# A change to a kernel

A Trainium2 kernel in raw Bass. Each change is traced through the code before it is run; then its result is given, and at the end why.

## The inputs

From the reference program:

~~~python
kernel_name = 'mk_macaron_d1_jaxref_r4_07f131'
~~~

The reference program's inputs, by name, type and shape:

~~~text
L0_attn_x: float32 [4, 1024, 256]
L0_attn_ln1_w: float32 [256]
L0_attn_ln2_w: float32 [256]
L0_attn_wq: float32 [256, 256]
L0_attn_wk: float32 [256, 256]
L0_attn_wv: float32 [256, 256]
L0_attn_wo: float32 [256, 256]
L0_attn_wi: float32 [256, 16]
L0_attn_bi: float32 [16]
L0_attn_wf: float32 [256, 16]
L0_attn_bf: float32 [16]
L0_attn_w_gate: float32 [256, 704]
L0_attn_w_up: float32 [256, 704]
L0_attn_w_down: float32 [704, 256]
L0_ffn_gate_W: float32 [8, 256]
L0_ffn_gate_b: float32 [8]
L0_ffn_wi_W: float32 [1024, 256]
L0_ffn_wi_b: float32 [1024]
L0_ffn_wo_W: float32 [256, 1024]
L0_ffn_wo_b: float32 [256]
L0_ffn_lora_A: float32 [8, 4, 256]
L0_ffn_lora_B: float32 [8, 1024, 4]
~~~

## The kernel

This version passes the check below. Parts that the changes do not touch are left out, as marked.

~~~python
import numpy as np
import concourse.bass as bass
import concourse.mybir as mybir
from concourse.alu_op_type import AluOpType as ALU
P = 128
N_SEQ, SEQ, D = 4, 1024, 256
TILES = 4
BLOCK = TILES * P
BLOCKS = N_SEQ * SEQ // BLOCK
DC = D // P
F = 1024
FT = F // P
E, R = 8, 4
ER = E * R
GW = E + ER
H, HD = 16, 16
# ... lines 17 to 19 left out
IT = -(-I // P)
KI = D + 2 * H
QUAD = 4
NQ = H // QUAD
SLOTS = 6
STACK = SLOTS * HD
# ... lines 26 to 30 left out
class Signal:
    def __init__(self, sem, per, step=1):
        self.sem, self.per, self.step = sem, per, step
# ... lines 34 to 57 stand in the diff
        if steps:
            yield steps
def build(nc, a, out):
    from contextlib import ExitStack
    ctx = ExitStack()
    with ctx:
        def sb(name, shape, dt=F32):
            return ctx.enter_context(nc.sbuf_tensor(name, shape, dt))
        def sig(name, per=1, step=1):
            return Signal(ctx.enter_context(nc.semaphore(name)), per, step)
        ident = sb("ident", [P, P])
# ... lines 69 to 89 left out
        ln2 = sb("ln2", [P, DC])
# ... lines 91 to 109 left out
        fT = narrow[0:H].rearrange("h (j t) -> h j t", j=TILES)
# ... lines 111 to 119 left out
        hn = sb("hn", [P, TILES, D])
        hT_h, hT_l = pair("hT", [P, DC, BLOCK])
# ... lines 122 to 131 left out
        decay = sb("decay", [P, TILES * H + DC * TILES])
# ... lines 133 to 148 left out
        psum = [ctx.enter_context(nc.psum_tensor(f"bank{n}", [P, 512], F32)) for n in range(8)]
        T, U, A = psum[0:2], psum[2:4], psum[4:8]
        parts_d = nc.dram_tensor("parts_scratch", (2, 3, H, HD, BLOCK), BF16).ap()
        f_d = nc.dram_tensor("f_scratch", (TILES, NQ, QUAD * P), F32).ap()
        s_const = sig("const_loaded", 1, 16)
        s_early = [sig(f"early_loaded{n}", 1, 16) for n in range(5)]
        s_early_hi, s_early_lo = sig("early_hi"), sig("early_lo")
        s_late = [sig(f"late_loaded{n}", 1, 16) for n in range(2)]
        s_late_hi, s_late_lo = sig("late_hi"), sig("late_lo")
        s_setup = sig("setup_done")
        n_setup = 7
        s_xin = sig("x_loaded", 1, 16)
        s_xout = sig("x_stored", 1, 16)
        f_stats, f_mean, f_var = sig("f_stats", TILES), sig("f_mean", 6), sig("f_var")
        f_rstd, f_xn, f_xb = sig("f_rstd"), sig("f_xn", TILES), sig("f_xb")
# ... lines 164 to 170 stand in the diff
        a_tr, a_hh, a_hl = sig("a_tr", 2 * DC), sig("a_hh", 2 * DC), sig("a_hl", 2 * DC)
        a_q, a_q32 = sig("a_q", DC), sig("a_q32", DC)
        a_pa, a_r1, a_pb, a_pc = sig("a_pa", 2 * DC), sig("a_r1", 2 * DC), sig("a_pb", 2 * DC), sig("a_pc", 2 * DC)
        a_kv, a_k32, a_g, a_clip = sig("a_kv", 2 * TILES), sig("a_k32", TILES), sig("a_g", TILES), sig("a_clip", TILES)
        a_i, a_tf, a_v, a_f = sig("a_i", TILES), sig("a_tf", TILES), sig("a_v", TILES), sig("a_f", TILES)
        a_kT, a_fT, a_fTs, a_cum = sig("a_kT", DC), sig("a_fT"), sig("a_fTs", 2), sig("a_cum", TILES)
        a_dT, a_dec = sig("a_dT"), sig("a_dec")
        d_parts = sig("d_parts", 2 * 3 * DC, 16)
        d_f = sig("d_f", NQ, 16)
        d_stack = sig("d_stack", 3 * 2 * SLOTS, 16)
        d_fb = [sig(f"d_fb{n}", TILES, 16) for n in range(NQ)]
        a_D, a_S, a_P, a_wv, a_O = (sig(n, TILES * NQ) for n in ("a_D", "a_S", "a_P", "a_wv", "a_O"))
        a_oi, a_t1, a_o, a_den, a_y = sig("a_oi", TILES), sig("a_t1", TILES), sig("a_o", TILES), sig("a_den", 3 * TILES), sig("a_y", TILES)
        a_state, a_cm, a_cb = sig("a_state", TILES), sig("a_cm", TILES), sig("a_cb", 2 * TILES + 2)
        a_yT, a_yh, a_yl, a_wo, a_x2 = (sig(n, TILES) for n in ("a_yT", "a_yh", "a_yl", "a_wo", "a_x2"))
        a_gu, a_th, a_m1, a_m, a_mh, a_ml, a_md = sig("a_gu", 2 * IT), sig("a_th", IT), sig("a_m1", IT), sig("a_m", IT), sig("a_mh", IT), sig("a_ml", IT), sig("a_md", IT)
        a_x3 = sig("a_x3", TILES)
        woT = a["wo"].rearrange("(c p) n -> p c n", p=P)
        half_ft = FT // 2
        early = [(z, a["wi"][0:P], wi_h[:, 0], wi_l[:, 0]), (xc, a["wi"][P:D], wi_h[:, 1], wi_l[:, 1]),
# ... lines 191 to 198 left out
        late = [(rows_of("wq"), wq_h, wq_l, ln1, 1.0), (rows_of("wkv"), wkv_h, wkv_l, ln1, 1.0),
# ... lines 200 to 204 left out
        def late_stage(n):
            hi = late[n][1]
            rows, c, cols = hi.shape
            return arena[0:rows, n % 2, 0:c * cols].rearrange("p (c n) -> p c n", c=c)
        consts = [(ident[:], a["ident"]), (ident4[:], a["ident4"]), (headmask[:], a["headmask"]),
# ... lines 210 to 213 left out
                  (gate_bias[:], a["gate_bias"].partition_broadcast(P)),
                  (ln1[:], a["ln1"]), (ln2[:], a["ln2"])]
        def flat(ap):
# ... lines 217 to 245 stand in the diff
            def load_x(b):
                sp.dma_start(x_in[:], a["x"][bass.ds(b, 1)].rearrange("a j p d -> p (a j) d")).then_inc(s_xin.sem, 16)
            sp.dma_start(x_in[:], a["x"][0].rearrange("j p d -> p j d")).then_inc(s_xin.sem, 16)
            for n, (stage, src, hi, lo) in enumerate(early):
# ... lines 250 to 252 left out
                sp.dma_start(dst, src).then_inc(s_early[n].sem, 16)
                if n == 0:
                    for to, of in consts:
                        sp.dma_start(to, of).then_inc(s_const.sem, 16)
            for n, (src, hi, lo, _, _) in enumerate(late):
                sp.wait_ge(s_late_lo.sem, s_late_lo.at(0, late_count(n - 1) if n > 1 else 0))
                sp.dma_start(late_stage(n), src).then_inc(s_late[n % 2].sem, 16)
# ... lines 260 to 274 stand in the diff
                    sp.wait_ge(sem.sem, sem.at(b, DC * (u + 1)))
                    for m in range(DC):
                        sp.dma_start(parts_d[u, n, m * HH:(m + 1) * HH].rearrange("h e t -> (h e) t"), part[:, m]
# ... lines 278 to 284 stand in the diff
                sp.wait_ge(s_const.sem, s_const.at(len(consts), 0))
                sp.wait_ge(d_parts.sem, value)
                if j:
                    sp.wait_ge(a_S.sem, a_S.at(b, (j - 1) * NQ))
                else:
                    sp.wait_ge(a_S.sem, a_S.at(b - 1, TILES * NQ))
                tokens = slice(j * P, (j + 1 if j else 2) * P)
                to = slice(j % 2 * P, (j % 2 + 1 if j else 2) * P)
                for u, (dst, order) in enumerate(((qs, (0, 0, 1, 1, 0, 2)), (ks, (0, 1, 0, 1, 2, 0)))):
                    for slot, n in enumerate(order):
                        sp.dma_start(dst[slot * HD:(slot + 1) * HD, :, to],
                                     parts_d[u, n, :, :, tokens].rearrange("h e t -> e h t")).then_inc(d_stack.sem, 16)
            def load_f(b, u):
                j, g = divmod(u, NQ)
                value = held(sp, d_f.at(b, NQ))
                sp.wait_ge(s_const.sem, s_const.at(len(consts), 0))
                sp.wait_ge(d_f.sem, value)
                sp.wait_ge(a_P.sem, a_P.at(b, u - NQ + 1))
# ... lines 303 to 320 stand in the diff
            nc.gpsimd.memset(minus_half[:], -0.5).then_inc(s_setup.sem, 1)
            def stats(run, b, first, k):
                if isinstance(run, int) and run == 0:
# ... lines 324 to 326 left out
            def normal(run, b, first, k):
                pool.wait_ge(f_xn.sem, f_xn.at(run, TILES))
                x = x_in if first else x_out
                bias = half_wo_b[:].unsqueeze(1).to_broadcast([P, TILES, D])
                nc.gpsimd.tensor_tensor(x[:], x[:], bias, ALU.add).then_inc(f_xb.sem, 1)
            def tr(run, b, first, k):
# ... lines 333 to 344 left out
            def split(b, u):
                for m in range(DC):
                    n = DC * u + m
                    pool.wait_ge(a_pb.sem, a_pb.at(b, n + 1))
                    nc.gpsimd.tensor_tensor(pc[:, m], r1[:, m], pb[:, m], ALU.subtract).then_inc(a_pc.sem, 1)
            def mix(b, u):
# ... lines 351 to 359 left out
                nc.gpsimd.tensor_tensor(wv[:, heads], vp[:, j, heads], w, ALU.mult).then_inc(a_wv.sem, 1)
            def aln2(b, k):
# ... lines 362 to 365 left out
                nc.gpsimd.tensor_tensor(xc[:], xc[:], z[:], ALU.add).then_inc(a_xx.sem, 1)
            def gu(b, i):
                rows = P if i < IT - 1 else last_rows
                pool.wait_ge(a_mh.sem, a_mh.at(b, i + 1))
                if i > 1:
                    pool.wait_ge(a_md.sem, a_md.at(b, i - 1))
# ... lines 372 to 378 stand in the diff
            nc.scalar.mul(half_wo_b[:], wo_b, 0.5).then_inc(s_setup.sem, 1)
            for n, (stage, src, hi, lo) in enumerate(early):
                act.wait_ge(s_early[n].sem, s_early[n].at(1, 0))
                nc.scalar.copy(flat(hi), flat(stage[0:hi.shape[0]])).then_inc(s_early_hi.sem, 1)
                if lo is None:
                    act.wait_ge(s_early_lo.sem, s_early_lo.at(n + 1, 0))
                    nc.scalar.copy(hi[LS:LS + 1], flat(stage[LS:LS + 1])).then_inc(s_early_hi.sem, 1)
            def late_hi(n):
                src, hi, lo, factors, const = late[n]
# ... lines 388 to 392 left out
            def tr(run, b, first, k):
                for c in range(DC):
                    act.wait_ge(f_tr.sem, f_tr.at(run, c + 1))
                    act.wait_ge(f_up.sem, f_up.at(run - 1, FT))
                    nc.scalar.copy(xT_h[:, c], T[c][:]).then_inc(f_xh.sem, 1)
            def lora(run, b, first, k):
                act.wait_ge(f_uT.sem, f_uT.at(run, 1))
                nc.scalar.copy(u_st[0:2 * ER], T[1][0:2 * ER]).then_inc(f_uh.sem, 1)
                act.wait_ge(f_ul.sem, f_ul.at(run - 1, 1))
                nc.scalar.copy(u_hi.bitcast(F32R), T[1][2 * ER:LS]).then_inc(f_uh.sem, 1)
            def relu(run, b, first, f):
                act.wait_ge(f_up.sem, f_up.at(run, f + 1))
                act.wait_ge(f_dn.sem, f_dn.at(run, f - 1))
                nc.scalar.activation(r_h[:, f % 2], U[f % 2][:], ACT.Relu).then_inc(f_rh.sem, 1)
            def atr(b, k):
# ... lines 408 to 417 stand in the diff
                    act.wait_ge(a_tr.sem, a_tr.at(b, DC + c + 1))
                    act.wait_ge(a_kv.sem, a_kv.at(b, 2 * TILES))
                    nc.scalar.copy(hT_h[:, c], A[c][:]).then_inc(a_hh.sem, 1)
            def q(b, m):
                act.wait_ge(a_q.sem, a_q.at(b, m + 1))
                act.wait_ge(a_oi.sem, a_oi.at(b - 1, TILES))
                nc.scalar.copy(q32[:, m], A[2 + m][:]).then_inc(a_q32.sem, 1)
                act.wait_ge(d_parts.sem, d_parts.at(b - 1, 6 * DC))
                nc.scalar.copy(pa[:, m], A[2 + m][:]).then_inc(a_pa.sem, 1)
                second_part(b, m)
            def second_part(b, n):
                act.wait_ge(a_r1.sem, a_r1.at(b, n + 1))
                nc.scalar.copy(pb[:, n % DC], r1[:, n % DC]).then_inc(a_pb.sem, 1)
            def kv(b, j):
                act.wait_ge(a_kv.sem, a_kv.at(b, 2 * j + 1))
                act.wait_ge(a_state.sem, a_state.at(b - 1, TILES))
                nc.scalar.copy(k32[:, j], A[0][:, 0:D]).then_inc(a_k32.sem, 1)
# ... lines 435 to 438 left out
                nc.scalar.activation(fg[:, j], g32[:, j, H:2 * H], ACT.Tanh, scale=0.5).then_inc(a_tf.sem, 1)
            def kT(b, k):
                act.wait_ge(d_parts.sem, d_parts.at(b, 3 * DC))
# ... lines 442 to 447 stand in the diff
                act.wait_ge(a_fT.sem, a_fT.at(b, 1))
                act.wait_ge(d_f.sem, d_f.at(b - 1, NQ))
                src = A[0][0:H].rearrange("h (j t) -> h j t", j=TILES)
                nc.scalar.copy(fTz[:, :, 1:P], src[:, :, 1:P]).then_inc(a_fTs.sem, 1)
                nc.scalar.copy(fT[:], src).then_inc(a_fTs.sem, 1)
            def dec(b, k):
                act.wait_ge(a_dT.sem, a_dT.at(b, 1))
                act.wait_ge(a_cb.sem, a_cb.at(b, 0))
                nc.scalar.copy(decay[:], A[1][:, 0:TILES * H + DC * TILES]).then_inc(a_dec.sem, 1)
            def yT_(b, j):
                act.wait_ge(a_yT.sem, a_yT.at(b, j + 1))
# ... lines 459 to 462 left out
                nc.scalar.copy(flat(yT_h[:]), A[0][:, 0:D]).then_inc(a_yh.sem, 1)
            def gu(b, i):
                rows = P if i < IT - 1 else last_rows
                act.wait_ge(a_gu.sem, a_gu.at(b, 2 * i + 1))
                nc.scalar.activation(th[:rows], A[2][:rows], ACT.Tanh, scale=0.5).then_inc(a_th.sem, 1)
                act.wait_ge(a_m.sem, a_m.at(b, i + 1))
                if i > 1:
# ... lines 470 to 476 stand in the diff
            v.memset(cb[:], 0.0).then_inc(s_setup.sem, 1)
            v.memset(keep[:], 1.0).then_inc(s_setup.sem, 1)
# ... lines 479 to 481 left out
            def split_early():
                count = 0
                for n, (stage, src, hi, lo) in enumerate(early):
# ... lines 485 to 487 left out
                    if lo is not None:
                        v.tensor_tensor(flat(lo), s, flat(hi).bitcast(F32), ALU.subtract).then_inc(s_early_lo.sem, 1)
                        continue
                    v.tensor_tensor(hi[LS:LS2], s[LS:LS2], hi[LS:LS2].bitcast(F32), ALU.subtract).then_inc(s_early_lo.sem, 1)
                    v.tensor_tensor(hi[ER:2 * ER], s[ER:2 * ER], hi[ER:2 * ER].bitcast(F32), ALU.subtract
                                    ).then_inc(s_early_lo.sem, 1)
            def late_lo(n):
                src, hi, lo, factors, const = late[n]
                dve.wait_ge(s_late[n % 2].sem, s_late[n % 2].at(n // 2 + 1, 0))
                for c in range(hi.shape[1]):
                    dve.wait_ge(s_late_hi.sem, s_late_hi.at(late_count(n) + c + 1, 0))
                    v.scalar_tensor_tensor(lo[:, c], late_stage(n)[:, c], const if factors is None else factors[:, c:c + 1],
                                           hi[:, c].bitcast(F32), ALU.mult, ALU.subtract).then_inc(s_late_lo.sem, 1)
# ... lines 501 to 512 left out
            def stats(run, b, first, k):
# ... lines 514 to 524 left out
            def normal(run, b, first, k):
# ... lines 526 to 531 left out
            def tr(run, b, first, k):
# ... lines 533 to 535 left out
            def gate(run, b, first, k):
# ... lines 537 to 553 left out
                for n in range(3):
                    v.tensor_tensor(u_rep[:, :, n].rearrange("p j (e r) -> p j e r", e=E),
                                    routed[:, :, E:GW].rearrange("p j (e r) -> p j e r", e=E),
                                    onehot[:].unsqueeze(3).to_broadcast([P, TILES, E, R]), ALU.mult).then_inc(f_u.sem, 1)
            def lora(run, b, first, k):
                dve.wait_ge(f_uh.sem, f_uh.at(run, 2))
                v.tensor_tensor(u_st[2 * ER:LS], T[1][2 * ER:LS], u_hi, ALU.subtract).then_inc(f_ul.sem, 1)
            def relu(run, b, first, f):
                dve.wait_ge(f_rh.sem, f_rh.at(run, f + 1))
                dve.wait_ge(f_dn.sem, f_dn.at(run, f - 1))
                v.scalar_tensor_tensor(r_l[:, f % 2], U[f % 2][:], 0.0, r_h[:, f % 2].bitcast(F32), ALU.max, ALU.subtract
                                       ).then_inc(f_rl.sem, 1)
            def fin(run, b, first, k):
                dve.wait_ge(f_dn.sem, f_dn.at(run, FT))
                dve.wait_ge(f_xb.sem, f_xb.at(run, 1))
                if first:
                    dve.wait_ge(a_xc.sem, a_xc.at(b - 1, 1))
# ... lines 571 to 579 stand in the diff
                moments(a_st, a_mv, a_mean, b, 0, 1e-5)
                v.scalar_tensor_tensor(a_sm[:, 0], a_mv[:, 4], 0.25, a_mv[:, 5], ALU.mult, ALU.add).then_inc(a_small.sem, 1)
                v.tensor_scalar(a_sm[:, 5], a_mv[:, 2], 1.0 / D, None, ALU.mult).then_inc(a_small.sem, 1)
                dve.wait_ge(a_small.sem, a_small.at(b, 2))
                v.scalar_tensor_tensor(a_sm[:, 5], a_mv[:, 4], 0.25, a_sm[:, 5], ALU.mult, ALU.add).then_inc(a_small.sem, 1)
            def az(b, k):
                dve.wait_ge(a_pow.sem, a_pow.at(b, 1))
                dve.wait_ge(a_xx.sem, a_xx.at(b - 1, 1))
                v.tensor_tensor(a_sm[:, 3], a_sm[:, 1], a_sm[:, 1], ALU.mult).then_inc(a_small.sem, 1)
                for j in range(TILES):
                    v.tensor_scalar(z[:, j], x_mid[:, j], a_mv[:, 3, j:j + 1], a_sm[:, 1, j:j + 1], ALU.subtract, ALU.mult
                                    ).then_inc(a_z.sem, 1)
                dve.wait_ge(a_small.sem, a_small.at(b, 4))
                v.tensor_tensor(a_sm[:, 3], a_sm[:, 3], a_sm[:, 5], ALU.mult).then_inc(a_small.sem, 1)
                dve.wait_ge(a_small.sem, a_small.at(b, 5))
                v.tensor_scalar(a_sm[:, 0], a_sm[:, 3], 1e-6, None, ALU.add).then_inc(a_small.sem, 1)
            def anormal(b, k):
                dve.wait_ge(a_pow.sem, a_pow.at(b, 2))
                dve.wait_ge(a_tr.sem, a_tr.at(b, 0))
                for j in range(TILES):
                    dve.wait_ge(a_z.sem, a_z.at(b, j + 1))
                    v.tensor_scalar(hn[:, j], z[:, j], a_sm[:, 2, j:j + 1], None, ALU.mult).then_inc(a_h.sem, 1)
# ... lines 602 to 608 stand in the diff
                    v.tensor_tensor(hT_l[:, c], A[c][:], hT_h[:, c].bitcast(F32), ALU.subtract).then_inc(a_hl.sem, 1)
            def q(b, m):
                dve.wait_ge(a_pa.sem, a_pa.at(b, m + 1))
                dve.wait_ge(a_pc.sem, a_pc.at(b, 0))
                v.tensor_tensor(r1[:, m], A[2 + m][:], pa[:, m], ALU.subtract).then_inc(a_r1.sem, 1)
            def kv(b, j):
                dve.wait_ge(a_k32.sem, a_k32.at(b, j + 1))
                dve.wait_ge(a_tf.sem, a_tf.at(b, 0))
                v.tensor_tensor(g32[:, j], A[0][:, D:D + 2 * H], gate_bias[:], ALU.add).then_inc(a_g.sem, 1)
# ... lines 618 to 621 left out
                v.tensor_tensor(vp[:, j, :, 0:HD], A[1][:, 0:D].rearrange("p (h d) -> p h d", h=H),
                                vp[:, j, :, HD:HV].to_broadcast([P, H, HD]), ALU.mult).then_inc(a_v.sem, 1)
                dve.wait_ge(a_tf.sem, a_tf.at(b, j + 1))
                v.tensor_scalar(fg[:, j], fg[:, j], 0.5, 0.5, ALU.mult, ALU.add).then_inc(a_f.sem, 1)
            def kT(b, k):
                for m in range(DC):
                    dve.wait_ge(a_pa.sem, a_pa.at(b, DC + m + 1))
                    dve.wait_ge(a_pc.sem, a_pc.at(b, m + 1))
                    v.tensor_tensor(r1[:, m], A[2 + m][:], pa[:, m], ALU.subtract).then_inc(a_r1.sem, 1)
            def fT_(b, k):
# ... lines 632 to 635 left out
            def scan(b, u):
# ... lines 637 to 639 left out
            def score(b, u):
# ... lines 641 to 646 left out
            def carry(b, j):
# ... lines 648 to 667 left out
            def state(b, j):
# ... lines 669 to 676 left out
                if j == TILES - 1:
                    v.tensor_scalar(flat(cb[:]), flat(cb[:]), keep[:, 0:1], None, ALU.mult).then_inc(a_cb.sem, 1)
                    v.tensor_scalar(keep[:], keep[:], -1.0, 1.0, ALU.mult, ALU.add).then_inc(a_cb.sem, 1)
            def yT_(b, j):
                dve.wait_ge(a_yh.sem, a_yh.at(b, j + 1))
                v.tensor_tensor(flat(yT_l[:]), A[0][:, 0:D], flat(yT_h[:]).bitcast(F32), ALU.subtract).then_inc(a_yl.sem, 1)
            def wo(b, j):
                dve.wait_ge(a_wo.sem, a_wo.at(b, j + 1))
                v.tensor_tensor(z[:, j], A[0][:, D:2 * D], z[:, j], ALU.add).then_inc(a_x2.sem, 1)
                dve.wait_ge(a_x2.sem, a_x2.at(b, j + 1))
                v.bn_stats(a_st[:, j], z[:, j]).then_inc(a_stats.sem, 1)
            def aln2(b, k):
                dve.wait_ge(a_stats.sem, a_stats.at(b, 2 * TILES))
                even, odd = a_st[:, :, 1], a_st[:, :, 4]
                v.tensor_tensor(a_mv[:, 0], even, even, ALU.mult).then_inc(a_mean.sem, 1)
                v.tensor_tensor(a_mv[:, 1], odd, odd, ALU.mult).then_inc(a_mean.sem, 1)
                v.tensor_tensor(a_mv[:, 2], a_st[:, :, 2], a_st[:, :, 5], ALU.add).then_inc(a_mean.sem, 1)
                dve.wait_ge(a_mean.sem, a_mean.at(b, 8))
                v.tensor_tensor(a_mv[:, 3], a_mv[:, 0], a_mv[:, 1], ALU.add).then_inc(a_mean.sem, 1)
                dve.wait_ge(a_mean.sem, a_mean.at(b, 9))
# ... lines 697 to 702 stand in the diff
                for j in range(TILES):
                    v.tensor_scalar(hn[:, j], z[:, j], a_sm[:, 4, j:j + 1], None, ALU.mult).then_inc(a_h.sem, 1)
            def gu(b, i):
# ... lines 706 to 708 left out
                v.scalar_tensor_tensor(gm[:rows], th[:rows], 1.0, A[2][:rows], ALU.add, ALU.mult).then_inc(a_m1.sem, 1)
                dve.wait_ge(a_m1.sem, a_m1.at(b, i + 1))
                dve.wait_ge(a_gu.sem, a_gu.at(b, 2 * i + 2))
                v.tensor_tensor(gm[:rows], A[3][:rows], gm[:rows], ALU.mult).then_inc(a_m.sem, 1)
            def mfin(b, k):
                dve.wait_ge(a_md.sem, a_md.at(b, IT))
                dve.wait_ge(a_xx.sem, a_xx.at(b, 1))
                dve.wait_ge(s_xout.sem, s_xout.at(b, 0))
                for j in range(TILES):
                    v.tensor_tensor(x_out[:, j], A[j // 2][:, (j % 2) * D:(j % 2 + 1) * D], xc[:, j], ALU.add
# ... lines 719 to 729 stand in the diff
                (lh, ll), (rh, rl) = left, right
                nc.tensor.matmul(dst, lh, rh, start=first, stop=False, **more)
                yield
                nc.tensor.matmul(dst, ll, rh, start=False, stop=False, **more)
                yield
                return nc.tensor.matmul(dst, lh, rl, start=False, stop=last, **more)
# ... lines 736 to 742 stand in the diff
                        done = nc.tensor.transpose(T[c][:, j * P:(j + 1) * P], xn[:, j, c * P:(c + 1) * P], ident[:])
                        if j == TILES - 1:
                            done.then_inc(f_tr.sem, 1)
                        yield
            def gate(run, b, first, k):
                pe.wait_ge(f_x32.sem, f_x32.at(run, DC))
                for j in range(TILES):
                    for c in range(DC):
                        done = nc.tensor.matmul(T[0][:, j * GW:(j + 1) * GW], xT[:, c, j * P:(j + 1) * P], route_w[:, c],
# ... lines 752 to 755 left out
            def up(run, b, first, f):
                if isinstance(run, int) and run == 0 and f == 0:
                    pe.wait_ge(s_early_hi.sem, s_early_hi.at(len(early) + 1, 0))
                    pe.wait_ge(s_early_lo.sem, s_early_lo.at(n_early_lo, 0))
                pe.wait_ge(f_rl.sem, f_rl.at(run, f - 1))
# ... lines 761 to 765 left out
            def lora(run, b, first, k):
                pe.wait_ge(f_u.sem, f_u.at(run, 3))
                pe.wait_ge(f_xl.sem, f_xl.at(run, DC))
                for j in range(TILES):
                    done = nc.tensor.transpose(T[1][0:LS, j * P:(j + 1) * P], flat(u_rep[:, j]), ident[:])
                    if j == TILES - 1:
                        done.then_inc(f_uT.sem, 1)
                    yield
            def act_(run, b, first, f):
                pe.wait_ge(f_ul.sem, f_ul.at(run, 1))
                pe.wait_ge(f_uh.sem, f_uh.at(run, 1))
                nc.tensor.matmul(U[f % 2][:], lora_b[0:LS2, f * P:(f + 1) * P], u_st[0:LS2], start=False, stop=True
# ... lines 778 to 783 stand in the diff
                pe.wait_ge(f_rl.sem, f_rl.at(run, f + 1))
                for j in range(TILES):
                    t = slice(j * P, (j + 1) * P)
                    done = yield from product(T[j // 2][:, tiles(j)], (r_h[:, f % 2, t], r_l[:, f % 2, t]), (wo_h[:, f], wo_l[:, f]),
                                              f == 0 and j % 2 == 0, f == FT - 1, skip_group_check=True)
                    if j == TILES - 1:
# ... lines 790 to 800 stand in the diff
            def atr2(b, k):
                pe.wait_ge(a_x2.sem, a_x2.at(b, TILES))
                pe.wait_ge(a_cb.sem, a_cb.at(b, 2 * TILES))
                for c in range(DC):
                    for j in range(TILES):
                        pe.wait_ge(a_h.sem, a_h.at(b, TILES + j + 1))
                        done = nc.tensor.transpose(A[c][:, j * P:(j + 1) * P], hn[:, j, c * P:(c + 1) * P], ident[:])
                        if j == TILES - 1:
                            done.then_inc(a_tr.sem, 1)
                        yield
            def q(b, m):
                if isinstance(b, int) and b == 0 and m == 0:
                    pe.wait_ge(s_late_lo.sem, s_late_lo.at(late_count(len(late)), 0))
                pe.wait_ge(a_m.sem, a_m.at(b - 1, IT))
                cols = slice(m * P, (m + 1) * P)
                for c in range(DC):
                    pe.wait_ge(a_hl.sem, a_hl.at(b, c + 1))
                    done = yield from product(A[2 + m][:], (wq_h[:, c, cols], wq_l[:, c, cols]), (hT_h[:, c], hT_l[:, c]),
                                              c == 0, c == DC - 1)
                    if c == DC - 1:
# ... lines 821 to 831 stand in the diff
                    for c in range(DC):
                        done = yield from product(A[n][:, 0:hi_col - lo_col], (hT_h[:, c, t], hT_l[:, c, t]),
                                                  (wkv_h[:, c, lo_col:hi_col], wkv_l[:, c, lo_col:hi_col]), c == 0, c == DC - 1)
                        if c == DC - 1:
                            done.then_inc(a_kv.sem, 1)
                        yield
            def kT(b, k):
                pe.wait_ge(a_k32.sem, a_k32.at(b, TILES))
                for m in range(DC):
                    pe.wait_ge(a_r1.sem, a_r1.at(b, m + 1))
                    for j in range(TILES):
                        done = nc.tensor.transpose(A[2 + m][:, j * P:(j + 1) * P], k32[:, j, m * P:(m + 1) * P], ident[:])
                        if j == TILES - 1:
                            done.then_inc(a_kT.sem, 1)
                        yield
            def fT_(b, k):
                pe.wait_ge(a_f.sem, a_f.at(b, TILES))
                pe.wait_ge(a_g.sem, a_g.at(b, TILES))
                for j in range(TILES):
                    done = nc.tensor.transpose(A[0][0:H, j * P:(j + 1) * P], fg[:, j], ident[:])
                    if j == TILES - 1:
                        done.then_inc(a_fT.sem, 1)
                    yield
            def dec(b, k):
                value = held(pe, a_cum.at(b, TILES))
# ... lines 857 to 868 left out
            def score(b, u):
                j, g = divmod(u, NQ)
                pe.wait_ge(d_stack.sem, d_stack.at(b, 2 * SLOTS * max(j, 1)))
# ... lines 872 to 876 left out
                for n in range(QUAD):
# ... lines 878 to 881 left out
                    yield
            def mix(b, u):
# ... lines 884 to 889 left out
                for n in range(QUAD):
                    h = QUAD * g + n
                    done = nc.tensor.matmul(A[0][:, h * HV:(h + 1) * HV], pt[:, u % 2, n * P:(n + 1) * P], vp[:, j, h],
# ... lines 893 to 899 stand in the diff
                pe.wait_ge(a_cb.sem, a_cb.at(b, 2 * j))
                t = slice(j * P, (j + 1) * P)
                for m in range(DC):
# ... lines 903 to 905 left out
                    yield
            def state(b, j):
# ... lines 908 to 915 left out
            def yT_(b, j):
                pe.wait_ge(a_y.sem, a_y.at(b, j + 1))
                pe.wait_ge(a_o.sem, a_o.at(b, j + 1))
                for c in range(DC):
                    done = nc.tensor.transpose(A[0][:, c * P:(c + 1) * P], y[:, j % 2, c * P:(c + 1) * P], ident[:])
                    if c == DC - 1:
                        done.then_inc(a_yT.sem, 1)
                    yield
            def wo(b, j):
# ... lines 925 to 930 left out
            def gu(b, i):
# ... lines 932 to 945 left out
            def mdown(b, i):
# ... lines 947 to 962 left out
def kernel(**inputs):
# ... lines 964 to 966 left out
    att = lambda name: g["L0_attn_" + name]
    ffn = lambda name: g["L0_ffn_" + name]
    cat = np.concatenate
    lora = ffn("lora_B").transpose(0, 2, 1).reshape(ER, F)
    bias = ffn("wi_b")[None]
    head = np.arange(P) // HD
    arrays = {
# ... lines 974 to 981 left out
        "ident": np.eye(P, dtype=np.float32), "ident4": np.tile(np.eye(P, dtype=np.float32), (1, QUAD)),
# ... lines 983 to 993 left out
~~~

## The check

Each version is built for the chip and then run in the instruction-level simulator with its race detector on. The run must end, and the outputs must be finite and agree with the reference within bounds. A version can fail by a data race, a semaphore race, a deadlock, NaN or inf, wrong values, a read of memory that it has not written, or a refusal by the build. The simulator fills memory that was never written with NaN and refuses most reads of bytes that still belong to an earlier tile.

## Change 1, to the kernel above

~~~diff
--- before.py
+++ after.py
@@ -34,24 +34,23 @@
     def at(self, run, count):
         value = (run * self.per + count) * self.step
         return max(value, 0) if isinstance(value, int) else value
-def iteration(ffn2, att, ffn1, ffn2_next):
-    present = {"2": ffn2, "a": att, "1": ffn1, "n": ffn2_next, "m": ffn1}
+def iteration(ffn1, ffn2, att, ffn1_next, att_next):
+    present = {"1": ffn1, "2": ffn2, "a": att, "n": ffn1_next, "m": att_next}
     order = """
-        1 load; 2 normal; a kv 0; a kv 1; 2 tr; a kv 2; 2 up 0; a kv 3; 2 up 1 & 2 gate; a kT; a fT; 2 lora; a decay;
-        2 act 0; 2 act 1; 2 up 2; 2 down 0; 2 act 2; a copy; 2 up 3; 2 down 1; 2 act 3; a stack 0; 2 down 2; 1 stats; a scan 0; a scan 1;
-        2 up 4; 2 act 4; 1 normal; a score 0; a score 1; a scan 2; a scan 3; a carry 0;
-        a mix 0 & 2 down 3; a score 2; a mix 1 & 2 up 5; 2 act 5; a score 3; a stack 2; a mix 2 & 2 down 4; a scan 4;
-        a mix 3 & 2 up 6; a sum 0; a state 0; 2 act 6; a score 4; a scan 5; 2 down 5; a score 5; a yT 0; 2 up 7; 2 act 7; a wo 0;
-        a carry 1; a scan 6;
-        a mix 4 & 2 down 6; a score 6; a scan 7; a mix 5 & 2 down 7; 2 fin; a score 7; a stack 3; a mix 6; a scan 8; a mix 7;
-        a sum 1; a state 1; a score 8; 1 tr; a yT 1; a scan 9; a score 9; 1 up 0; a wo 1; a carry 2; 1 up 1; a scan 10;
-        a mix 8 & 1 gate; a score 10; a scan 11; a mix 9; a score 11; a mix 10; a scan 12; 1 lora;
-        a mix 11; a sum 2; a state 2; 1 act 0; 1 act 1; a score 12; 1 up 2; a yT 2; a scan 13; a score 13; 1 down 0; 1 act 2; a wo 2;
-        a carry 3; a scan 14; 1 up 3; a mix 12 & 1 down 1; a score 14; 1 act 3; a scan 15; a mix 13 & 1 up 4; a score 15;
-        a mix 14 & 1 down 2; 1 act 4; a mix 15 & 1 up 5; a sum 3; a state 3; 1 down 3; 1 act 5; a yT 3; 1 up 6; a wo 3; 1 down 4;
-        a ln2; 1 act 6; 1 up 7; 1 down 5; a tr2; 1 act 7; 1 down 6; 1 down 7; 1 fin;
-        a gu 0; a gu 1; m stats; a mdown 0; a gu 2; m z; a mdown 1; a gu 3; m normal; a mdown 2; a gu 4; a mdown 3; a gu 5; m tr;
-        a mdown 4; m q 0; a mdown 5; m q 1; a mfin; n stats"""
+        a kv 0; 1 up 3; a kv 1; 1 down 1; 1 act 3; a kv 2; 1 up 4; a kv 3; 1 down 2; 1 act 4; a fT; a kT; 1 up 5; a k2; a copy;
+        1 down 3; 1 act 5; a decay; 2 stats; 1 up 6; 2 normal; 1 down 4; 1 act 6; 1 up 7; a stack 0; 1 down 5; 1 act 7; a scan 0; a scan 1;
+        a score 0; a score 1; a scan 2; a scan 3; a carry 0;
+        a mix 0 & 1 down 6; a score 2; a mix 1 & 1 down 7; 1 fin; a score 3; a stack 2; a scan 4; a mix 2; a mix 3; n load;
+        a sum 0; a state 0; 2 tr; a score 4; a scan 5; a score 5; a yT 0; 2 up 0; a wo 0; a carry 1; 2 up 1; a scan 6;
+        a mix 4 & 2 gate; a score 6; a scan 7; a mix 5; a score 7; a stack 3; a mix 6; a scan 8; 2 lora; a mix 7;
+        a sum 1; a state 1; 2 act 0; 2 act 1; a score 8; 2 up 2; a yT 1; a scan 9; a score 9; 2 down 0; 2 act 2; a wo 1; a carry 2;
+        a scan 10; a mix 8 & 2 up 3; a score 10; a scan 11; a mix 9 & 2 down 1; 2 act 3; a score 11; a mix 10 & 2 up 4;
+        a scan 12; a mix 11; a sum 2; a state 2; n stats; a score 12; 2 down 2; 2 act 4; a yT 2; n normal; a scan 13; a score 13; 2 up 5;
+        a wo 2; a carry 3; a scan 14; a mix 12 & 2 down 3; 2 act 5; a score 14; a scan 15; a mix 13 & 2 up 6; a score 15;
+        a mix 14; a mix 15; a sum 3; a state 3; 2 down 4; 2 act 6; a yT 3; 2 up 7; a wo 3; a ln2; 2 down 5; 2 act 7; a normal2; 2 down 6; a tr2;
+        2 down 7; 2 fin; a gu 0; n tr; a gu 1; n up 0; a mdown 0; n up 1 & n gate; a gu 2; m stats; a mdown 1; n lora; a gu 3; m z;
+        n act 0; n act 1; a mdown 2; m normal; a gu 4; a mdown 3; a gu 5; m tr; a mdown 4; m q 0; n up 2; a mdown 5; a mfin;
+        m q 1; n down 0; n act 2"""
     for group in order.split(";"):
         steps = [step.split() for step in group.split("&")]
         steps = [(stage, name, int(k[0]) if k else 0) for stage, name, *k in steps if present[stage]]
@@ -164,7 +163,8 @@
         f_tr, f_x32, f_xh, f_xl = sig("f_tr", DC), sig("f_x32", DC), sig("f_xh", DC), sig("f_xl", DC)
         f_route, f_sel, f_u = sig("f_route"), sig("f_sel", 6), sig("f_u", 3)
         f_uT, f_uh, f_ul = sig("f_uT"), sig("f_uh", 2), sig("f_ul")
-        f_up, f_rh, f_rl, f_dn, f_y = sig("f_up", FT), sig("f_rh", FT), sig("f_rl", FT), sig("f_dn", FT), sig("f_y", TILES)
+        f_up, f_rh, f_rl, f_dn = sig("f_up", FT), sig("f_rh", FT), sig("f_rl", FT), sig("f_dn", FT)
+        f_mid, f_out = sig("f_mid", TILES), sig("f_out", TILES)
         a_stats, a_mean, a_small = sig("a_stats", 2 * TILES), sig("a_mean", 11), sig("a_small", 7)
         a_pow = sig("a_pow", 3)
         a_z, a_h, a_xc, a_xx = sig("a_z", TILES), sig("a_h", 2 * TILES), sig("a_xc"), sig("a_xx")
@@ -217,29 +217,29 @@
             return ap.rearrange("p a b -> p (a b)") if len(ap.shape) == 3 else ap
         def held(engine, value):
             return value if isinstance(value, int) else engine.snap(value)
-        def ffn1_run(b):
-            return 0 if isinstance(b, int) and b == 0 else b * 2 - 1
         def schedule(engine, steps):
-            def play(t, run2, att, run1, run_next):
-                runs = {"1": (run1, t, True), "2": (run2, t - 2, False), "n": (run_next, t - 1, False), "a": (att,), "m": (t,)}
-                for group in iteration(run2 is not None, att is not None, run1 is not None, run_next is not None):
+            ended = object()
+            def play(t, run1, run2, run_next):
+                att = not isinstance(t, int) or 1 <= t <= BLOCKS
+                runs = {"1": (run1, t, True), "2": (run2, t - 2, False), "n": (run_next, t + 1, True),
+                        "a": (t - 1,), "m": (t,)}
+                for group in iteration(run1 is not None, run2 is not None, att, run_next is not None, run1 is not None):
                     named = [(steps.get(("a_" if stage in "am" else "f_") + name), stage, k) for stage, name, k in group]
                     running = [step(*runs[stage], k) for step, stage, k in named if step]
                     while running:
                         running = [step for step in running if step is not None and next(step, ended) is not ended]
-                    if t is first and group[0][:2] == ("1", "normal") and "setup" in steps:
-                        steps["setup"]()
-                    if t is first and group[0][:2] == ("1", "act") and group[0][2] < len(late) and "late" in steps:
+                    if isinstance(t, int) and t == -1 and group[0][1] == "normal" and "early" in steps:
+                        steps["early"]()
+                    if isinstance(t, int) and (t, group[0][0], group[0][1]) in ((-1, "n", "down"), (0, "1", "down")) and group[0][2] < len(late) and "late" in steps:
                         steps["late"](group[0][2])
-            ended = object()
-            first = 0
-            play(first, None, None, 0, None)
-            first = None
-            play(1, None, 0, 1, 2)
-            with engine.Fori(2, BLOCKS) as t:
-                play(t, t * 2 - 2, t - 1, t * 2 - 1, t * 2)
-            play(BLOCKS, 2 * BLOCKS - 2, BLOCKS - 1, None, 2 * BLOCKS - 1)
-            play(BLOCKS + 1, 2 * BLOCKS - 1, None, None, None)
+            play(-1, None, None, 0)
+            play(0, 0, None, 1)
+            play(1, 1, None, 2)
+            with engine.Fori(2, BLOCKS - 1) as t:
+                play(t, t * 2 - 2, t * 2 - 1, t * 2)
+            play(BLOCKS - 1, 2 * BLOCKS - 4, 2 * BLOCKS - 3, None)
+            play(BLOCKS, None, 2 * BLOCKS - 2, None)
+            play(BLOCKS + 1, None, 2 * BLOCKS - 1, None)
         block = ctx.enter_context(nc.Block())
         @block.sync
         def _(sp):
@@ -260,15 +260,15 @@
             def load(run, b, first, k):
                 if isinstance(b, int) and b == 0:
                     return
-                value = held(sp, f_y.at(ffn1_run(b - 1), TILES))
+                value = held(sp, f_mid.at(b - 1, TILES))
                 sp.wait_ge(s_const.sem, s_const.at(len(consts), 0))
-                sp.wait_ge(f_y.sem, value)
+                sp.wait_ge(f_mid.sem, value)
                 load_x(b)
             def fin(run, b, first, k):
                 if not first:
-                    value = held(sp, f_y.at(run, TILES))
+                    value = held(sp, f_out.at(b, TILES))
                     sp.wait_ge(s_const.sem, s_const.at(len(consts), 0))
-                    sp.wait_ge(f_y.sem, value)
+                    sp.wait_ge(f_out.sem, value)
                     sp.dma_start(out[bass.ds(b, 1)].rearrange("a j p d -> p (a j) d"), x_out[:]).then_inc(s_xout.sem, 16)
             def store_parts(b, u):
                 for n, (sem, part) in enumerate(((a_pa, pa), (a_pb, pb), (a_pc, pc))):
@@ -278,7 +278,6 @@
                                      ).then_inc(d_parts.sem, 16)
             def q(b, m):
                 if m == DC - 1:
-                    sp.wait_ge(d_stack.sem, d_stack.at(b - 1, 3 * 2 * SLOTS))
                     store_parts(b, 0)
             def load_stack(b, j):
                 value = held(sp, d_parts.at(b, 2 * 3 * DC))
@@ -303,18 +302,19 @@
                 sp.wait_ge(a_wv.sem, a_wv.at(b, u - NQ + 1))
                 sp.dma_start(dm[:, g], f_d[j, g].partition_broadcast(P)).then_inc(d_fb[g].sem, 16)
             def fT_(b, k):
-                store_parts(b, 1)
                 sp.wait_ge(a_fTs.sem, a_fTs.at(b, 1))
                 for g in range(NQ):
                     sp.wait_ge(d_fb[g].sem, d_fb[g].at(b - 1, TILES))
                 for g in range(NQ):
                     sp.dma_start(f_d[:, g].rearrange("j (h t) -> h j t", h=QUAD), fTz[QUAD * g:QUAD * (g + 1)]).then_inc(d_f.sem, 16)
+            def k2(b, k):
+                store_parts(b, 1)
                 for u in range(NQ):
                     load_f(b, u)
             def mix(b, u):
                 if u + NQ < TILES * NQ:
                     load_f(b, u + NQ)
-            schedule(sp, {"f_load": load, "f_fin": fin, "a_q": q, "a_fT": fT_, "a_stack": load_stack, "a_mix": mix})
+            schedule(sp, {"f_load": load, "f_fin": fin, "a_q": q, "a_fT": fT_, "a_k2": k2, "a_stack": load_stack, "a_mix": mix})
             sp.wait_ge(s_xout.sem, s_xout.at(BLOCKS, 0))
         @block.gpsimd
         def _(pool):
@@ -372,7 +372,7 @@
                 nc.gpsimd.tensor_tensor(m_l[:rows, i % 2], gm[:rows], m_h[:rows, i % 2].bitcast(F32), ALU.subtract
                                         ).then_inc(a_ml.sem, 1)
             schedule(pool, {"f_stats": stats, "f_normal": normal, "f_tr": tr, "a_stats": astats, "a_z": az, "a_q": lambda b, m: split(b, 0) if m else None,
-                            "a_kT": lambda b, k: split(b, 1), "a_mix": mix, "a_ln2": aln2, "a_gu": gu})
+                            "a_k2": lambda b, k: split(b, 1), "a_mix": mix, "a_ln2": aln2, "a_gu": gu})
         @block.scalar
         def _(act):
             act.wait_ge(s_const.sem, s_const.at(len(consts), 0))
@@ -408,10 +408,10 @@
                 for c in range(DC):
                     act.wait_ge(a_tr.sem, a_tr.at(b, c + 1))
                     act.wait_ge(a_gu.sem, a_gu.at(b - 1, 2 * IT))
-                    nc.scalar.copy(hT_h[:, c], U[c][:]).then_inc(a_hh.sem, 1)
+                    nc.scalar.copy(hT_h[:, c], T[c][:]).then_inc(a_hh.sem, 1)
             def acopy(b, k):
                 act.wait_ge(a_x3.sem, a_x3.at(b - 1, TILES))
-                act.wait_ge(f_y.sem, f_y.at(ffn1_run(b), TILES))
+                act.wait_ge(f_mid.sem, f_mid.at(b, TILES))
                 nc.scalar.copy(xc[:], x_mid[:]).then_inc(a_xc.sem, 1)
             def atr2(b, k):
                 for c in range(DC):
@@ -442,6 +442,7 @@
                 for m in range(DC):
                     act.wait_ge(a_kT.sem, a_kT.at(b, m + 1))
                     nc.scalar.copy(pa[:, m], A[2 + m][:]).then_inc(a_pa.sem, 1)
+            def k2(b, k):
                 for m in range(DC):
                     second_part(b, DC + m)
             def fT_(b, k):
@@ -470,7 +471,7 @@
                     act.wait_ge(a_md.sem, a_md.at(b, i - 1))
                 nc.scalar.copy(m_h[:rows, i % 2], gm[:rows]).then_inc(a_mh.sem, 1)
             schedule(act, {"late": late_hi, "f_tr": tr, "a_copy": acopy, "f_lora": lora, "f_act": relu, "a_tr": atr, "a_q": q, "a_kv": kv, "a_kT": kT,
-                           "a_fT": fT_, "a_decay": dec, "a_yT": yT_, "a_tr2": atr2, "a_gu": gu})
+                           "a_k2": k2, "a_fT": fT_, "a_decay": dec, "a_yT": yT_, "a_tr2": atr2, "a_gu": gu})
         @block.vector
         def _(dve):
             v = nc.vector
@@ -571,9 +572,9 @@
                 x, to = (x_in, x_mid) if first else (x_out, x_out)
                 for j in range(TILES):
                     v.scalar_tensor_tensor(to[:, j], T[j // 2][:, (j % 2) * D:(j % 2 + 1) * D], 0.5, x[:, j],
-                                           ALU.mult, ALU.add).then_inc(f_y.sem, 1)
+                                           ALU.mult, ALU.add).then_inc((f_mid if first else f_out).sem, 1)
             def astats(b, k):
-                dve.wait_ge(f_y.sem, f_y.at(ffn1_run(b), TILES))
+                dve.wait_ge(f_mid.sem, f_mid.at(b, TILES))
                 for j in range(TILES):
                     v.bn_stats(a_st[:, j], x_mid[:, j]).then_inc(a_stats.sem, 1)
                 dve.wait_ge(a_stats.sem, a_stats.at(b, TILES))
@@ -602,7 +603,7 @@
             def atr(b, k):
                 for c in range(DC):
                     dve.wait_ge(a_hh.sem, a_hh.at(b, c + 1))
-                    v.tensor_tensor(hT_l[:, c], U[c][:], hT_h[:, c].bitcast(F32), ALU.subtract).then_inc(a_hl.sem, 1)
+                    v.tensor_tensor(hT_l[:, c], T[c][:], hT_h[:, c].bitcast(F32), ALU.subtract).then_inc(a_hl.sem, 1)
             def atr2(b, k):
                 for c in range(DC):
                     dve.wait_ge(a_hh.sem, a_hh.at(b, DC + c + 1))
@@ -697,6 +698,7 @@
                 v.tensor_scalar(a_mv[:, 5], a_mv[:, 2], 1.0 / D, 1e-6, ALU.mult, ALU.add).then_inc(a_mean.sem, 1)
                 dve.wait_ge(a_mean.sem, a_mean.at(b, 11))
                 v.scalar_tensor_tensor(a_sm[:, 3], a_mv[:, 3], 0.5, a_mv[:, 5], ALU.mult, ALU.add).then_inc(a_small.sem, 1)
+            def normal2(b, k):
                 dve.wait_ge(a_pow.sem, a_pow.at(b, 3))
                 dve.wait_ge(a_tr.sem, a_tr.at(b, DC))
                 dve.wait_ge(a_pc.sem, a_pc.at(b, 2 * DC))
@@ -719,11 +721,11 @@
                                     ).then_inc(a_x3.sem, 1)
             dve.wait_ge(s_setup.sem, s_setup.at(n_setup, 0))
             dve.wait_ge(s_const.sem, s_const.at(len(consts), 0))
-            schedule(dve, {"setup": split_early, "late": late_lo, "f_stats": stats, "f_normal": normal, "f_tr": tr, "f_gate": gate, "f_lora": lora,
+            schedule(dve, {"early": split_early, "late": late_lo, "f_stats": stats, "f_normal": normal, "f_tr": tr, "f_gate": gate, "f_lora": lora,
                            "f_act": relu, "f_fin": fin, "a_stats": astats, "a_z": az, "a_normal": anormal, "a_tr": atr, "a_q": q, "a_kv": kv, "a_kT": kT, "a_fT": fT_,
                            "a_scan": scan, "a_score": score, "a_carry": carry, "a_sum": sum_, "a_state": state, "a_yT": yT_,
                            "a_wo": wo, "a_ln2": aln2,
-                           "a_tr2": atr2, "a_gu": gu, "a_mfin": mfin})
+                           "a_normal2": normal2, "a_tr2": atr2, "a_gu": gu, "a_mfin": mfin})
         @block.tensor
         def _(pe):
             def product(dst, left, right, first=True, last=True, **more):
@@ -736,7 +738,12 @@
             def tiles(j):
                 return slice((j % 2) * D, (j % 2 + 1) * D)
             def tr(run, b, first, k):
-                pe.wait_ge(f_y.sem, f_y.at(run - 1, TILES))
+                if first:
+                    pe.wait_ge(f_mid.sem, f_mid.at(b - 1, TILES))
+                    pe.wait_ge(f_out.sem, f_out.at(b - 3, TILES))
+                else:
+                    pe.wait_ge(f_mid.sem, f_mid.at(min(b + 2, BLOCKS - 1) if isinstance(b, int) else b + 2, TILES))
+                    pe.wait_ge(f_out.sem, f_out.at(b - 1, TILES))
                 for c in range(DC):
                     for j in range(TILES):
                         pe.wait_ge(f_xn.sem, f_xn.at(run, j + 1))
@@ -778,6 +785,8 @@
                                  ).then_inc(f_up.sem, 1)
                 yield
             def down(run, b, first, f):
+                if f == 0 and first:
+                    pe.wait_ge(a_hl.sem, a_hl.at(b - 1, DC))
                 if f == 0:
                     pe.wait_ge(f_u.sem, f_u.at(run, 3))
                     pe.wait_ge(f_ul.sem, f_ul.at(run, 1))
@@ -790,11 +799,12 @@
                         done.then_inc(f_dn.sem, 1)
                     yield
             def atr(b, k):
-                pe.wait_ge(f_rl.sem, f_rl.at(ffn1_run(b), FT))
+                pe.wait_ge(f_mid.sem, f_mid.at(b, TILES))
+                pe.wait_ge(f_out.sem, f_out.at(b - 2, TILES))
                 pe.wait_ge(a_h.sem, a_h.at(b, TILES))
                 for c in range(DC):
                     for j in range(TILES):
-                        done = nc.tensor.transpose(U[c][:, j * P:(j + 1) * P], hn[:, j, c * P:(c + 1) * P], ident[:])
+                        done = nc.tensor.transpose(T[c][:, j * P:(j + 1) * P], hn[:, j, c * P:(c + 1) * P], ident[:])
                         if j == TILES - 1:
                             done.then_inc(a_tr.sem, 1)
                         yield
@@ -821,11 +831,11 @@
                         done.then_inc(a_q.sem, 1)
                     yield
             def kv(b, j):
-                if j == 0:
-                    pe.wait_ge(a_x3.sem, a_x3.at(b - 1, TILES))
                 pe.wait_ge(a_g.sem, a_g.at(b, j))
                 t = slice(j * P, (j + 1) * P)
                 for n, (lo_col, hi_col) in enumerate(((0, KI), (KI, KI + D))):
+                    if j == 0:
+                        pe.wait_ge(a_x3.sem, a_x3.at(b - 1, 2 * (n + 1)))
                     if n:
                         pe.wait_ge(a_v.sem, a_v.at(b, j))
                         pe.wait_ge(a_hl.sem, a_hl.at(b, DC))
@@ -893,7 +903,8 @@
                                             start=True, stop=True)
                     if n == QUAD - 1:
                         done.then_inc(a_O.sem, 1)
-                    yield
+                    for _ in range(3):
+                        yield
             def carry(b, j):
                 if j == 0:
                     pe.wait_ge(a_dec.sem, a_dec.at(b, 1))
~~~

### Trace

1. Hunks in order.
 - `iteration`: new stage table and order string; the stages are 1, 2, a, n, m.
 - Signals: `f_y` is split into `f_mid` and `f_out`, each with per TILES=4.
 - `schedule`: `ffn1_run` goes, run numbers are new, and `early`/`late` hooks move.
 - sync: `load` and `fin` use the new signals; `q` loses a `d_stack` wait; `store_parts(b, 1)` and the first `load_f` move to `k2`.
 - gpsimd: `split(b, 1)` moves to `a_k2`.
 - scalar: `atr` reads T instead of U; `k2` is split from `kT`.
 - vector: `fin`, `astats`, `atr` (T), and `normal2` split from `aln2`.
 - tensor: new waits in `tr`, `down`, `atr` (now bank T) and `kv`; three yields in `mix`.

2. Run numbers. BLOCKS = 4·1024/512 = 8. t=-1: n is run 0, block 0. t=0: stage 1 is run 0, n is run 1. t=1: 1 is run 1, n is run 2. Loop t=2..6: run1=2t-2 (block t), run2=2t-1 (block t-2), next=2t (block t+1). t=2 gives 2, 3, 4; t=6 gives 10, 11, 12. t=7: 1 is run 12 (`2 * BLOCKS - 4`), 2 is run 13 (block 5). t=8: run 14, block 6. t=9: run 15, block 7. Each n run is resumed as stage 1 under the same number, and all 16 runs occur once. Attention has t-1 = 0..7 and m has 0..7.

3. Is each FFN step played exactly once per ffn1 run? Under n: load, stats, normal, tr, up 0-2, gate, lora, act 0-2, down 0. Under 1: up 3-7, act 3-7, down 1-7, fin. Complete. Every f signal rises in run order: in one iteration stage 1 finishes all ups, acts and downs before stage 2 begins them, and 2 does so before n. `2 stats` and `2 normal` precede `n stats` and `n normal`.

4. U and `r_h`. `up f` waits `f_rl.at(run, f - 1)`, and `relu f` waits `f_dn.at(run, f - 1)`. Stage 1 order: up 3, down 1, act 3, up 4, down 2, act 4, up 5, down 3, act 5, up 6, down 4, act 6, up 7, down 5, act 7. Up 5 needs relu 3, issued earlier; relu 5 needs downs 0-3, issued earlier. For `n up 2; ... n down 0; n act 2`, relu 2 needs one down, which precedes it. No cycle.

5. T now carries `atr` as well. Could `m tr` overwrite T while an FFN reader is active? At t=3, PE has already passed `n lora` (`f_u.at(run, 3)`, so the routing chain that starts from T[0] has finished, and `f_xl`) and `n act 0` (`f_ul.at(run, 1)`). The DVE subtraction that raises `f_ul` itself waits for `f_uh.at(run, 2)`, so both T[1] copies are complete. The older readers are the two fins: `f_mid.at(b, TILES)` = 16 and `f_out.at(b - 2, TILES)` = 8, both from this iteration. At t=7, with no n, the fin waits alone cover T. At t=0 `f_out.at(-2, 4)` clamps to 0.

6. Does T get overwritten after `atr` before ScalarE and VectorE have read it? The next writer is `n down 0`, with b=t+1, waiting on `a_hl.at(b - 1, DC)`: count 4t+2, exactly block t's first two. DVE's read follows `a_hh`, so both readers are covered. At t=7 the next writer is `2 tr` of t=8; PE passed `a_hl.at(7, c + 1)` in `m q`. Closed. `down 0` opens the banks with start=True at j%2==0, so the transposes leave nothing in the sums.

7. The FFN `tr` waits. Stage 2, t=2: `f_mid.at(b + 2)` is block 2's fin, played before `2 tr`; `f_out.at(b - 1)` = 4(t-3)+4 = 0. At t=8, `min(8, 7)` = 7, count 32, all that exist; at t=9 also 32. n: `f_mid.at(b - 1)` is block t and `f_out.at(b - 3)` is block t-2, and `2 fin` precedes `n tr`. No unreachable value and no unguarded fin.

8. `x_in`, `x_mid`, `x_out`. `load` of t+1 waits for `f_mid` 4(t+1), raised by `1 fin`, which is placed before `n load`. On sync the steps ahead of it, `a stack 2` (`a_S` 4, score 3) and the `load_f` calls (pool mixes), need nothing from the load. `1 fin` overwrites `x_mid` after `a_xc.at(b - 1, 1)`, from `a copy` earlier in the iteration. `mfin` of block t-1 waits `s_xout.at(b, 0)`: the store of block t-2 is issued at `2 fin`, earlier. `2 stats` of block t-2 follows its `mfin` by an iteration.

9. The dropped `d_stack` wait. It ordered the stack loads of b-1 (reads of `parts_d`) before `store_parts(b, 0)`. Is anything else left? Stacks 0, 2 and 3 give 3·12 = 36 DMAs. PE's score with j=3 waits `2 * SLOTS * max(j, 1)` = 36, all of them. PE's `q` of block b comes later in its order, `a_q` gates ScalarE's `pa` copy, and sync waits for `a_pa` before its first store. The full completion count has thus been observed upstream, which is what the Trainium skill's DMA page demands before dependent traffic. DRAM is ordered. For `d_stack` itself, `load_stack(b, 0)` waits `a_S.at(b - 1, 16)`, behind that same 36.

10. fT before kT. PE `fT_` writes A[0] after `a_g` 4, and each `a_g` follows `a_k32`, so the `k32` copy is out. ScalarE `kT` still waits `d_parts.at(b, 3 * DC)`, raised by stores issued at the preceding `m q 1`. `k2` on ScalarE waits `a_r1` from DVE's `kT`, whose `a_pa` input comes from ScalarE's earlier `kT`. Sync: `fT_` stores `f_d` after `a_fTs` and the `d_fb` waits; `k2` stores the parts and then `load_f` waits `d_f`. `store_parts(b, 1)` needs `a_pa` 2·DC, raised only after ScalarE's 3·DC wait, so its increments cannot meet that wait early.

11. `kv` with j=0: `a_x3.at(b - 1, 2 * (n + 1))`. `mfin` reads A[j // 2], so A[0] is finished at 2 and A[1] at 4. n=0 writes A[0], n=1 writes A[1]. DVE may still read A[1] while PE writes A[0], but the PSUM page's collision rule is per bank, and these differ. `m q 1` after `a mfin` writes A[3], guarded by `a_m.at(b - 1, IT)`.

12. `normal2`: it waits on `a_pow` 3 from the pool's `aln2`, played earlier, and stands before `a tr2`, which needs `a_h` TILES+j+1. `m stats` then reuses `a_sm[:, 0]` and `[:, 5]`; `normal2` has read `[:, 4]` earlier on DVE. `m z` overwrites z after `a_xx`. `hn` for m is written after `a_tr.at(b, 0)`.

13. `scan 4` now stands before `mix 2`. The DVE schedule has no mix entry, so its own order (score 3, scan 4, sum 0) does not alter. Its `dm` slice is `load_f(b, 4)`, issued at `mix 0` behind `a_P` and `a_wv` count 1. The scan body is left out. The extra yields in `mix` only alter interleaving among different banks.

14. Setup hooks. `early` fires once, after `n normal` at t=-1; PE's `up` for run 0, f 0 waits for its counts. `late(0)` fires at t=-1 after `n down 0`, and, as far as `late` has entries, `late(1..7)` after `1 down 1..7` at t=0; with `a` absent, `a mix 0 & 1 down 6` filters to the down, so it still fires. Sync reaches `n load` of block 1 only after issuing all late loads, and the last of those needs a late step before `1 fin`. No cycle. `m q` waits for the full late count.

15. Weighing. No printed line yields an overwrite, a cycle or a mismatched count. The riskiest new access is `atr` into T; it is closed by the `f_mid`/`f_out` waits, the lora waits already passed, and `a_hl.at(b - 1, DC)` in `down`. The dropped `d_stack` wait is covered by the PE score wait of 36. What remains is overlays in the omitted allocations (`narrow`, `arena`). The forecast is a pass.

Verdict before the run: it passes the check (chance of passing: 83 in 100).

### Result

The version passed the check.

## Why change 1 passed

A near version deadlocked:

~~~text
DeadlockException: Deadlock detected!
simulate(): machine quiescent with 11 timeline(s) still parked — deadlock:
  Core 0: DVE waits for ACT, ACT waits for SP, SP waits for DVE.
  The program has branches, so an instruction said to be still to come may never run.
  Core 0: DVE is stuck at I-2420 (TensorScalarPtr, kernel.py:500): late_hi (Sem110) is 2 and must be >= 3. ACT I-1437 (Activation, kernel.py:391) would add 1, but ACT is stuck at it; 11 more instructions would add to it.
[cut]
~~~

From that version to this one:

~~~diff
--- before.py
+++ after.py
@@ -231,5 +231,5 @@
                     if isinstance(t, int) and t == -1 and group[0][1] == "normal" and "early" in steps:
                         steps["early"]()
-                    if isinstance(t, int) and t == 0 and group[0][1] == "down" and group[0][2] < len(late) and "late" in steps:
+                    if isinstance(t, int) and (t, group[0][0], group[0][1]) in ((-1, "n", "down"), (0, "1", "down")) and group[0][2] < len(late) and "late" in steps:
                         steps["late"](group[0][2])
             play(-1, None, None, 0)
~~~

The near version broke in the `late` hook. The rule comes from the code: late loads share two semaphores and arena slots, and `late_lo(n)` waits `late_count(n) + c + 1`, so late steps must play as 0, 1, 2 and so on.

With the new order string, a first-FFN run plays `down 0` under stage `n` and `down 1` onward under stage `1`; stage `2` is absent in these trips. The tuple test `((-1, "n", "down"), (0, "1", "down"))` plays `late(0)` at t=-1 and the rest from `1 down 1` at t=0, each once.

The near version tested only `t == 0` and `"down"`. There `1 down 1` came first and `n down 0` last, so `late(1)` ran before `late(0)`. ScalarE's `late_hi(1)` likely gave the printed value 2. VectorE's `late_lo(1)` needed `late_count(1) + 0 + 1`, the printed 3. ScalarE then likely stood in `late_hi(2)`, waiting for the third load. Sync held that load behind `s_late_lo.at(0, late_count(n - 1) if n > 1 else 0)`, which VectorE had not reached. That is the message's ring: DVE waits for ACT, ACT for SP, SP for DVE.

The moved `atr` into T holds through `f_mid`, `f_out`, the lora waits already passed, and the `a_hl` waits (`a_hl.at(b - 1, DC)` in `down`, at t=7 those in `m q`).

The trace in hindsight. Step 14 decided the hook: it places `late(0)` at t=-1 after `n down 0` and the others after `1 down` at t=0, which is the ascending order the counts need. It did not spell out that `late_lo` counts assume that order. Its "`late(1..7)`" rests on the length of `late`, which is left out.

Steps 5, 6 and 7 close the move of `atr` to T, and step 9 the dropped `d_stack` wait: 3·12 = 36, matched by `2 * SLOTS * max(j, 1)` at j=3.

The pass settles, for the simulator, the doubt in step 15 about omitted overlays; nothing was run on a chip.

To carry over. When a pipeline's order string moves the step that a one-time setup hook hangs on, list which stage and trip fire each hook index, and check that they come once each and in the order that the cumulative semaphore counts assume.
